# Layer-specific unit order in the pipelined two-layer cross-attention, with the query projections, their drains and nearby PSUM use rescheduled

A Trainium2 kernel in Tile, reviewed for correctness before it was run.

## The reference

~~~python
import numpy as np
import jax
import jax.numpy as jnp
def _softmax(x, axis=-1):
    return jax.nn.softmax(x, axis=axis)
def _gelu(x):
    return jax.nn.gelu(x, approximate=True)
def _silu(x):
    return jax.nn.silu(x)
def _sigmoid(x):
    return jax.nn.sigmoid(x)
def _layernorm(x, axis=-1, eps=1e-05):
    m = jnp.mean(x, axis=axis, keepdims=True)
    v = jnp.var(x, axis=axis, keepdims=True)
    return (x - m) / jnp.sqrt(v + eps)
def _scatter_add(tgt, idx, src, axis=0):
    return tgt.at[idx].add(src)
def _segment_sum(src, seg, n):
    return jax.ops.segment_sum(src, seg, n)
kernel_name = 'mk_xattn_seq_d2_seqx_r4_f7166e'
def setup_inputs(seed: int=0):
    np.random.seed(seed)
    _w = jnp.asarray
    def _rec_inputs():
        import jax
        import jax.numpy as jnp
        _rk = jax.random.key(seed)
        x = -0.0001108 + 0.9999 * jax.random.normal(jax.random.fold_in(_rk, 1), (64, 256, 320), jnp.float32)
        _lenS = 256 - jax.random.randint(jax.random.fold_in(_rk, 7), (64,), 0, max(1, 256 // 4) + 1, jnp.int32)
        _lenS2 = 77 - jax.random.randint(jax.random.fold_in(_rk, 8), (64,), 0, max(1, 77 // 4) + 1, jnp.int32)
        _ctx_2048P = jax.random.normal(jax.random.fold_in(_rk, 11), (64, 16, 512), jnp.float32)
        _ctx_2048c = jax.random.dirichlet(jax.random.fold_in(_rk, 511), 0.3 * jnp.ones((16,), jnp.float32), (64, 77))
        _ctx_2048t = jnp.einsum('bsk,bkd->bsd', _ctx_2048c, _ctx_2048P)
        _ctx_2048t = _ctx_2048t * jax.lax.rsqrt(jnp.mean(jnp.square(_ctx_2048t)) + 1e-12) * 0.953939
        ctx_2048 = -0.000395056 + 1.00006 * (_ctx_2048t + 0.3 * jax.random.normal(jax.random.fold_in(_rk, 611), (64, 77, 512), jnp.float32))
        fside_S_0 = jax.random.uniform(jax.random.fold_in(_rk, 12), (256,), jnp.float32, 0.0, 0.999706)
        return (x, ctx_2048, fside_S_0)
    x, ctx_2048, fside_S_0 = _rec_inputs()
    def _L0_xattn_setup():
        import jax, jax.numpy as jnp
        import numpy as np
        NUM_HEADS = 20
        TEXT_LEN = 77
        IP_SCALE = 1.0
        def _attend(q, k, v, sm_scale):
            scores = jnp.einsum('bhsd,bhld->bhsl', q, k) * sm_scale
            probs = jax.nn.softmax(scores, axis=-1)
            return jnp.einsum('bhsl,bhld->bhsd', probs, v)
        def _split_heads(x, h):
            b, s, c = x.shape
            return x.reshape(b, s, h, c // h).transpose(0, 2, 1, 3)
        def _merge_heads(x):
            b, h, s, d = x.shape
            return x.transpose(0, 2, 1, 3).reshape(b, s, h * d)
        key = jax.random.key(seed)
        ks = jax.random.split(key, 8)
        B, S, C, CC, L = (8, 1024, 320, 512, TEXT_LEN + 4)
        sd_q = 1.0 / np.sqrt(C)
        sd_kv = 1.0 / np.sqrt(CC)
        return {'hidden_states': jax.random.normal(ks[0], (B, S, C), jnp.float32), 'encoder_hidden_states': jax.random.normal(ks[1], (B, L, CC), jnp.float32), 'Wq': jax.random.normal(ks[2], (C, C), jnp.float32) * sd_q, 'Wk': jax.random.normal(ks[3], (C, CC), jnp.float32) * sd_kv, 'Wv': jax.random.normal(ks[4], (C, CC), jnp.float32) * sd_kv, 'Wk_ip': jax.random.normal(ks[5], (C, CC), jnp.float32) * sd_kv, 'Wv_ip': jax.random.normal(ks[6], (C, CC), jnp.float32) * sd_kv, 'Wo': jax.random.normal(ks[7], (C, C), jnp.float32) * sd_q, 'bo': jnp.zeros((C,), jnp.float32)}
    _L0_xattn_all = _L0_xattn_setup()
    _L0_xattn_in = {k: v for k, v in _L0_xattn_all.items() if k in ('Wq', 'Wk', 'Wv', 'Wk_ip', 'Wv_ip', 'Wo', 'bo')}
    del _L0_xattn_all
    def _L1_xattn_setup():
        import jax, jax.numpy as jnp
        import numpy as np
        HEADS = 20
        NUM_TOKENS = 4
        IP_SCALE = 1.0
        SEM_SCALE = 0.5
        RESCALE = 1.0
        EPS = 1e-12
        def _l2norm(x, axis=-1):
            n = jnp.sqrt(jnp.sum(x * x, axis=axis, keepdims=True))
            return x / jnp.maximum(n, EPS)
        key = jax.random.key(seed)
        ks = jax.random.split(key, 10)
        B, S, C = (2, 256, 320)
        T, E = (81, 512)
        inp = {'hidden_states': jax.random.normal(ks[0], (B, S, C), jnp.float32), 'encoder_hidden_states': jax.random.normal(ks[1], (B, T, E), jnp.float32), 'spatial_mask': jax.random.uniform(ks[2], (S,), jnp.float32), 'W_q': jax.random.normal(ks[3], (C, C), jnp.float32) * C ** (-0.5), 'W_k': jax.random.normal(ks[4], (E, C), jnp.float32) * E ** (-0.5), 'W_v': jax.random.normal(ks[5], (E, C), jnp.float32) * E ** (-0.5), 'W_k_ip': jax.random.normal(ks[6], (E, C), jnp.float32) * E ** (-0.5), 'W_v_ip': jax.random.normal(ks[7], (E, C), jnp.float32) * E ** (-0.5), 'W_out': jax.random.normal(ks[8], (C, C), jnp.float32) * C ** (-0.5), 'b_out': jnp.zeros((C,), jnp.float32)}
        return inp
    _L1_xattn_all = _L1_xattn_setup()
    _L1_xattn_in = {k: v for k, v in _L1_xattn_all.items() if k in ('W_q', 'W_k', 'W_v', 'W_k_ip', 'W_v_ip', 'W_out', 'b_out')}
    del _L1_xattn_all
    return {'x': x, 'ctx_2048': ctx_2048, 'fside_S_0': fside_S_0, 'L0_xattn_Wq': _L0_xattn_in['Wq'], 'L0_xattn_Wk': _L0_xattn_in['Wk'], 'L0_xattn_Wv': _L0_xattn_in['Wv'], 'L0_xattn_Wk_ip': _L0_xattn_in['Wk_ip'], 'L0_xattn_Wv_ip': _L0_xattn_in['Wv_ip'], 'L0_xattn_Wo': _L0_xattn_in['Wo'], 'L0_xattn_bo': _L0_xattn_in['bo'], 'L1_xattn_W_q': _L1_xattn_in['W_q'], 'L1_xattn_W_k': _L1_xattn_in['W_k'], 'L1_xattn_W_v': _L1_xattn_in['W_v'], 'L1_xattn_W_k_ip': _L1_xattn_in['W_k_ip'], 'L1_xattn_W_v_ip': _L1_xattn_in['W_v_ip'], 'L1_xattn_W_out': _L1_xattn_in['W_out'], 'L1_xattn_b_out': _L1_xattn_in['b_out']}
def reference(x, ctx_2048, fside_S_0, L0_xattn_Wq, L0_xattn_Wk, L0_xattn_Wv, L0_xattn_Wk_ip, L0_xattn_Wv_ip, L0_xattn_Wo, L0_xattn_bo, L1_xattn_W_q, L1_xattn_W_k, L1_xattn_W_v, L1_xattn_W_k_ip, L1_xattn_W_v_ip, L1_xattn_W_out, L1_xattn_b_out):
    import jax
    import jax.numpy as jnp
    def _L0_xattn_ref(hidden_states, encoder_hidden_states, Wq, Wk, Wv, Wk_ip, Wv_ip, Wo, bo):
        import jax, jax.numpy as jnp
        import numpy as np
        NUM_HEADS = 20
        TEXT_LEN = 77
        IP_SCALE = 1.0
        def _attend(q, k, v, sm_scale):
            scores = jnp.einsum('bhsd,bhld->bhsl', q, k) * sm_scale
            probs = jax.nn.softmax(scores, axis=-1)
            return jnp.einsum('bhsl,bhld->bhsd', probs, v)
        def _split_heads(x, h):
            b, s, c = x.shape
            return x.reshape(b, s, h, c // h).transpose(0, 2, 1, 3)
        def _merge_heads(x):
            b, h, s, d = x.shape
            return x.transpose(0, 2, 1, 3).reshape(b, s, h * d)
        residual = hidden_states
        B, S, C = hidden_states.shape
        H = NUM_HEADS
        D = C // H
        sm_scale = 1.0 / jnp.sqrt(jnp.asarray(D, hidden_states.dtype))
        text = encoder_hidden_states[:, :TEXT_LEN, :]
        ip = encoder_hidden_states[:, TEXT_LEN:, :]
        q = _split_heads(hidden_states @ Wq.T, H)
        k = _split_heads(text @ Wk.T, H)
        v = _split_heads(text @ Wv.T, H)
        out_text = _merge_heads(_attend(q, k, v, sm_scale))
        k_ip = _split_heads(ip @ Wk_ip.T, H)
        v_ip = _split_heads(ip @ Wv_ip.T, H)
        out_ip = _merge_heads(_attend(q, k_ip, v_ip, sm_scale))
        out = out_text + IP_SCALE * out_ip
        out = out @ Wo.T + bo
        return out + residual
    def _L1_xattn_ref(hidden_states, encoder_hidden_states, spatial_mask, W_q, W_k, W_v, W_k_ip, W_v_ip, W_out, b_out):
        import jax, jax.numpy as jnp
        import numpy as np
        HEADS = 20
        NUM_TOKENS = 4
        IP_SCALE = 1.0
        SEM_SCALE = 0.5
        RESCALE = 1.0
        EPS = 1e-12
        def _l2norm(x, axis=-1):
            n = jnp.sqrt(jnp.sum(x * x, axis=axis, keepdims=True))
            return x / jnp.maximum(n, EPS)
        B, S, C = hidden_states.shape
        H = HEADS
        Dh = C // H
        attn_scale = Dh ** (-0.5)
        residual = hidden_states
        text_ehs = encoder_hidden_states[:, :-NUM_TOKENS]
        ip_ehs = encoder_hidden_states[:, -NUM_TOKENS:]
        def heads(x):
            return x.reshape(B, -1, H, Dh).transpose(0, 2, 1, 3)
        q = heads(hidden_states @ W_q)
        k_t = heads(text_ehs @ W_k)
        v_t = heads(text_ehs @ W_v)
        scores_t = jnp.einsum('bhsd,bhtd->bhst', q, k_t) * attn_scale
        probs_t = jax.nn.softmax(scores_t, axis=-1)
        text_out = jnp.einsum('bhst,bhtd->bhsd', probs_t, v_t)
        text_out = text_out.transpose(0, 2, 1, 3).reshape(B, S, C)
        k_ip = heads(ip_ehs @ W_k_ip)
        v_ip = heads(ip_ehs @ W_v_ip)
        attn_scores = jnp.einsum('bhsd,bhnd->bhsn', q, k_ip) * attn_scale
        qsem = jnp.einsum('bhst,bte->bhse', probs_t, text_ehs)
        qsem = _l2norm(qsem)
        ip_n = _l2norm(ip_ehs)
        sem = jnp.einsum('bhse,bne->bhsn', qsem, ip_n)
        sem = jax.lax.stop_gradient(sem)
        fused = attn_scores + SEM_SCALE * sem
        probs_ip = jax.nn.softmax(fused, axis=-1)
        probs_ip = probs_ip * spatial_mask[None, None, :, None]
        ip_out = jnp.einsum('bhsn,bhnd->bhsd', probs_ip, v_ip)
        ip_out = ip_out.transpose(0, 2, 1, 3).reshape(B, S, C)
        out = text_out + IP_SCALE * ip_out
        out = out @ W_out + b_out
        out = out + residual
        return out / RESCALE
    x = _L0_xattn_ref(x, ctx_2048, L0_xattn_Wq, L0_xattn_Wk, L0_xattn_Wv, L0_xattn_Wk_ip, L0_xattn_Wv_ip, L0_xattn_Wo, L0_xattn_bo)
    x = _L1_xattn_ref(x, ctx_2048, fside_S_0, L1_xattn_W_q, L1_xattn_W_k, L1_xattn_W_v, L1_xattn_W_k_ip, L1_xattn_W_v_ip, L1_xattn_W_out, L1_xattn_b_out)
    return x
_drawn_inputs = setup_inputs
def setup_inputs(seed=0):
    import zlib
    import numpy as np
    out = dict(_drawn_inputs(seed))
    spreads = {'L0_xattn_bo': (0.0, 0.1), 'L1_xattn_b_out': (0.0, 0.1)}
    factors = {}
    for name, (base, spread) in spreads.items():
        noise = np.random.default_rng([zlib.crc32(name.encode()), seed]).standard_normal(out[name].shape)
        drawn = base * np.exp(spread * noise) if base else spread * noise
        out[name] = jnp.asarray(drawn.astype(out[name].dtype))
    for name, factor in factors.items():
        out[name] = (out[name] * factor).astype(out[name].dtype)
    return out
~~~

## The kernel before

This version passed the check below.

Parts that the change does not touch are left out, as marked.

~~~python
from contextlib import ExitStack
import concourse.bass as bass
import concourse.tile as tile
from concourse import mybir
from concourse.masks import make_identity
from concourse._compat import with_exitstack
F32 = mybir.dt.float32
AF = mybir.ActivationFunctionType
ALU = mybir.AluOpType
AX = mybir.AxisListType
PSUM = bass.MemoryType.PSUM
H = 20
D = 16
C = 320
E = 512
S = 256
T = 77
NIP = 4
TT = T - NIP
P = 128
KE = E // P
PAD = 32
CP = H * PAD
HALF = 64
GV = T + D + 1
M = 64
GR = GV - M
R0, R1 = T - M, TT - M
QR = 32
SLOTS = H + 4
UNITS = ((0, 0), (0, 1), (1, 0), (1, 1), (2, 0))
PLACES = (0, 24, 8, 32, 16)
HT = H - 4
NU = 2 * len(UNITS)
LAG = NU + 3
SCALE = D**-0.5
SEM = 0.5
EPS = 1e-12
def keep_order(tc, first):
    before = {}
    kept = {mybir.EngineType.PE, mybir.EngineType.Activation, mybir.EngineType.DVE, mybir.EngineType.Pool}
    for n, ins in enumerate(list(tc.nc.cur_bb.bb.instructions)):
        if ins.engine not in kept and not (ins.engine == mybir.EngineType.SP and n < first):
            continue
        if ins.engine in before:
            tc.add_manual_dep(
# ... lines 47 to 52 left out
def tile_two_cross_attentions(ctx: ExitStack, tc: tile.TileContext, a: dict, out: bass.AP):
    nc = tc.nc
    x_in, c_in, cip_in = a["x"], a["ctx"], a["ctx_ip"]
    NB = x_in.shape[1] // S
    NP = NB // 2
    S2 = 2 * S
    const = ctx.enter_context(tc.tile_pool(name="const", bufs=1))
    big = ctx.enter_context(tc.tile_pool(name="big", bufs=2))
    sp = ctx.enter_context(tc.tile_pool(name="sp", bufs=2))
    small = ctx.enter_context(tc.tile_pool(name="small", bufs=4))
    psc = ctx.enter_context(tc.tile_pool(name="psc", bufs=1, space=PSUM))
    dram = ctx.enter_context(tc.tile_pool(name="dram", bufs=1, space=bass.MemoryType.DRAM))
    ptr = ctx.enter_context(tc.tile_pool(name="ptr", bufs=2, space=PSUM))
    pms = ctx.enter_context(tc.tile_pool(name="pms", bufs=2, space=PSUM))
    def load_chan(name, queue):
        w = const.tile([P, 4, C], F32, tag=name, name=name)
        nc.vector.memset(w[HALF:, 2, :], 0.0)
        nc.vector.memset(w[:HALF, 3, :], 0.0)
        queue.dma_start(w[:, :2, :], a[name][: 2 * P, :].rearrange("(i p) c -> p i c", p=P))
        for b in range(2):
            queue.dma_start(w[b * HALF : (b + 1) * HALF, 2 + b, :], a[name][2 * P :, :])
        return w
    def load_out(name, queue):
        w = const.tile([P, 4, C], F32, tag=name, name=name)
        nc.vector.memset(w[HALF:, 2, :], 0.0)
        nc.vector.memset(w[:HALF, 3, :], 0.0)
        rows = a[name].rearrange("(h d) c -> h d c", d=PAD)[:, :D, :]
        for i in range(2):
            queue.dma_start(w[:, i, :], rows[8 * i : 8 * i + 8])
        for b in range(2):
            queue.dma_start(w[b * HALF : (b + 1) * HALF, 2 + b, :], rows[HT:])
        return w
    def load_ctx_weight(name, queue, into=None):
        w = const.tile([P, KE, C], F32, tag=name, name=name) if into is None else into
        queue.dma_start(w, a[name].rearrange("(k p) c -> p k c", p=P))
        return w
    def load_bias(name, queue):
        w = const.tile([P, 3], F32, tag=name, name=name)
        queue.dma_start(w[:, :2], a[name][: 2 * P, :].rearrange("(i p) o -> p (i o)", p=P))
        for b in range(2):
            queue.dma_start(w[b * HALF : (b + 1) * HALF, 2:], a[name][2 * P :, :])
        return w
    cts, xts = {}, {}
    def load_context(p):
        ct = cts[p] = big.tile([P, KE, 2, T], F32, tag="ct", name=f"ct{p}", bufs=3)
# ... lines 98 to 101 left out
    def channels(tag, name, bufs):
        t = big.tile([P, 2 * S2 + S], F32, tag=tag, name=name, bufs=bufs)
# ... lines 104 to 112 left out
    def load_rows(i):
        r0 = i * P
        n = min(P, NB * T - r0)
        cf = cfs[i] = sp.tile([P, KE, P], F32, tag="cf", name=f"cf{i}")
# ... lines 117 to 119 left out
    wk = [const.tile([P, KE, 2 * P], F32, tag=f"wk{l}", name=f"wk{l}") for l in range(2)]
    wk_last = const.tile([P, KE, P], F32, tag="wk_last", name="wk_last")
# ... lines 122 to 132 left out
    wkip = big.tile([P, KE, C], F32, tag="x", name="wkip", bufs=4)
    wvip = big.tile([P, KE, C], F32, tag="x", name="wvip", bufs=4)
    cip = big.tile([P, 2 * S2 + S], F32, tag="aT1", name="cip", bufs=1)
    cip = cip[:, : KE * NIP * NB].rearrange("p (k t) -> p k t", k=KE)
    smask = const.tile([P, 2], F32, tag="smask", name="smask")
# ... lines 138 to 151 left out
    ident = const.tile([P, P], F32, tag="ident", name="ident")
    make_identity(nc, ident)
    ones = const.tile([P, P], F32, tag="ones", name="ones")
    nc.vector.memset(ones, 1.0)
    def blocks(name, rows, n, width):
        m = const.tile([P, n], F32, tag=name, name=name)
# ... lines 158 to 173 left out
    rest1 = const.tile([P, 4, 2], F32, tag="rest1", name="rest1")
# ... lines 175 to 183 left out
    gv = [const.tile([P, 3, 4, GV], F32, tag=f"gv{b}", name=f"gv{b}") for b in range(2)]
    gr = [const.tile([P, 3, 2, GR], F32, tag=f"gr{b}", name=f"gr{b}") for b in range(2)]
# ... lines 186 to 191 left out
    v_rest = [const.tile([P, C], F32, tag=f"v_rest{b}", name=f"v_rest{b}") for b in range(2)]
    g_rest = [const.tile([P, R0], F32, tag=f"g_rest{b}", name=f"g_rest{b}") for b in range(2)]
    for t in (*v_rest, *g_rest):
        nc.vector.memset(t, 0.0)
    parts1 = [const.tile([P, 5, 2, M], F32, tag=f"parts1{i}", name=f"parts1{i}") for i in range(3)]
    for t in parts1:
        nc.vector.memset(t[:, 4], 0.0)
    vip_rows = dram.tile([NIP * NB, C], F32, tag="vip_rows", name="vip_rows")
    v_rows = {}
    kipT = const.tile([P, 3, NIP * NB], F32, tag="kipT", name="kipT")
    rip = const.tile([P, NIP * NB], F32, tag="rip", name="rip")
    def image_keys(i):
        ps = pms.tile([P, 512], F32, tag="ms", name=f"kip_ps{i}")
# ... lines 205 to 211 left out
    def image_rows():
        for r0 in range(0, NIP * NB, P):
            n = min(P, NIP * NB - r0)
            ps = pms.tile([P, 512], F32, tag="ms", name=f"vip_ps{r0}")
# ... lines 216 to 219 left out
            rows = small.tile([P, C], F32, tag="vm", name=f"vip_rows{r0}", bufs=1)
            nc.scalar.copy(rows[:n], ps[:n, :C])
            nc.sync.dma_start(vip_rows[r0 : r0 + n, :], rows[:n])
    def image_norms():
        sq = wkip.rearrange("p k c -> p (k c)")[:, : KE * NIP * NB].rearrange("p (k t) -> p k t", k=KE)
        nc.vector.tensor_mul(sq, cip, cip)
        ps = pms.tile([P, 512], F32, tag="ms", name="ss_ps")
# ... lines 227 to 232 left out
    def keys(l, p, i):
        nt = (T, TT)[l]
        if i == 0:
            kTs[l] = big.tile([P, 2, 2, T], F32, tag=f"kT{l}", name=f"kT{l}_{p}", bufs=1)
        ps = pms.tile([P, 512], F32, tag="ms", name=f"k_ps{l}_{p}_{i}")
# ... lines 238 to 243 left out
    def last_keys(p):
        ps = pms.tile([P, 512], F32, tag="ms", name=f"kl_ps{p}")
# ... lines 246 to 248 left out
        for l in range(2):
            nt = (T, TT)[l]
            kl = kls[l, p] = big.tile([P, 2, T], F32, tag=f"kl{l}", name=f"kl{l}_{p}", bufs=1 + l)
# ... lines 252 to 259 left out
    def keys_by_head(l, p, b):
        kbd = kbds[l, b] = big.tile([P, 3, 2, T], F32, tag=f"kbd{l}", name=f"kbd{l}_{p}_{b}")
# ... lines 262 to 268 left out
    def value_rows(i, l):
        n = min(P, NB * T - i * P)
        if l == 0:
            stage[i] = sp.tile([P, 2, C], F32, tag="vs", name=f"vs{i}", bufs=1)
        ps = pms.tile([P, 512], F32, tag="ms", name=f"v_ps{l}_{i}")
# ... lines 274 to 276 left out
        if l:
            v_rows[i] = dram.tile([P, 2, C], F32, tag="v_rows", name=f"v_rows{i}", bufs=8)
            nc.sync.dma_start(v_rows[i][:n], stage[i][:n])
            if (i + 2) * P < NB * T:
                load_rows(i + 2)
    def from_rows(to, l, p, b, t0, t1):
        r0 = (2 * p + b) * T
        at, end = r0 + t0, r0 + t1
# ... lines 285 to 292 left out
    def values(l, p, b):
        nt = (T, TT)[l]
        rem = nt - M
        vm = small.tile([P, C], F32, tag="vm", name=f"vm{l}_{p}_{b}", bufs=1)
        vr = v_rest[b] if l else small.tile([8 * rem, C], F32, tag="vr", name=f"vr{p}_{b}", bufs=1)
# ... lines 298 to 303 left out
    def place_values(l, p, b):
# ... lines 305 to 335 left out
        v0, vr0 = v0s[b] = (
            small.tile([P, H // 2, 2, D], F32, tag="v0", name=f"v0_{p}_{b}", bufs=2),
            small.tile([8 * rem, SLOTS, D], F32, tag="vr0", name=f"vr0_{p}_{b}", bufs=2),
# ... lines 339 to 355 left out
    def image_values(p, b):
        n, r0 = HT * NIP, (2 * p + b) * NIP
        vip = vips[p, b] = big.tile([n, 2 * P], F32, tag="vip", name=f"vip{p}_{b}", bufs=3)
# ... lines 359 to 364 left out
    def last_image_values(p, b):
        r0 = (2 * p + b) * NIP
        v = vips[p, b, "last"] = small.tile([P, NIP, HALF], F32, tag="vlast", name=f"vlast{p}_{b}", bufs=1)
        nc.sync.dma_start(v, vip_rows[r0 : r0 + NIP, 2 * P :].unsqueeze(0).broadcast_to([P, NIP, HALF]))
    grams = {}
    def gram(p, b):
        ct = cts[p]
        ps = pms.tile([P, 512], F32, tag="ms", name=f"g_ps{p}_{b}")
        for k in range(KE):
            nc.tensor.matmul(ps[:TT, :T], ct[:, k, b, :TT], ct[:, k, b, :], start=(k == 0), stop=(k == KE - 1))
        r = rip[:TT, (2 * p + b) * NIP : (2 * p + b + 1) * NIP]
        g = small.tile([P, T], F32, tag="gram", name=f"gram{p}_{b}", bufs=2)
        rows = small.tile([TT, R0], F32, tag="gram_rest", name=f"gram_rest{p}_{b}", bufs=2)
        nc.scalar.copy(g[:M, :M], ps[:M, :M])
        nc.scalar.copy(rows, ps[:TT, M:T])
        nc.gpsimd.tensor_mul(rows[:, R1:], rows[:, R1:], r)
        nc.gpsimd.tensor_scalar_mul(g[:M, M:TT], rows[:M, :R1], 2.0)
# ... lines 382 to 398 left out
    def halves(name, w, src):
        main, last = src
        ps = [pms.tile([P, 2, S], F32, tag="ms", name=f"{name}_{b}") for b in range(2)]
        for b in range(2):
            for k in range(2):
                for m in range(2):
                    nc.tensor.matmul(
                        ps[b][:, m, :], w[:, k, m * P : (m + 1) * P], main[:, k, b * S : (b + 1) * S],
                        start=(k == 0 and m == 0), stop=False,
                    )
        def rest():
            for m in range(2):
                for b in range(2):
                    rows = slice(b * HALF, (b + 1) * HALF)
                    nc.tensor.matmul(
                        ps[b][:, m, :], w[rows, 2 + b, m * P : (m + 1) * P], last[rows, :],
                        start=False, stop=(m == 1),
                    )
            return ps
        return rest
    held = {}
    def queries(l, p, m):
        main, last = xts[p]
        ps = pms.tile([P, 512], F32, tag="ms", name=f"q_ps{l}_{p}_{m}")
        if m < 2:
            q = qs[l, p, m] = big.tile([P, S2], F32, tag=f"q{l}{m}", name=f"q{l}_{p}_{m}", bufs=1)
            c = slice(m * P, (m + 1) * P)
            for i in range(2):
                nc.tensor.matmul(ps, wq[l][:, i, c], main[:, i, :], start=(i == 0), stop=False)
            for b in range(2):
                nc.tensor.matmul(ps[:, b * S : (b + 1) * S], wq[l][:, 2 + b, c], last, start=False, stop=(b == 1))
            nc.scalar.copy(q, ps)
            return
        to = [ps[s * HALF : (s + 1) * HALF, :S].rearrange("p (b t) -> p b t", b=2) for s in range(2)]
        for i in range(2):
            for s in range(2):
                nc.tensor.matmul(
                    to[s], wq[l][:, i, C - HALF :],
                    main[:, i, :].rearrange("p (b s t) -> p b s t", b=2, s=2)[:, :, s, :],
                    start=(i == 0), stop=False,
                )
        for b in range(2):
            for s in range(2):
                nc.tensor.matmul(
                    to[s][:, b, :], wq[l][:, 2 + b, C - HALF :], last[:, s * P : (s + 1) * P],
                    start=False, stop=(b == 1),
                )
        q = qs[l, p, 2] = big.tile([P, 2, P], F32, tag=f"q{l}2", name=f"q{l}_{p}_2", bufs=1)
        nc.scalar.copy(q.rearrange("p b t -> p (b t)"), ps[:, :S])
    def first_queries(p):
        rest = halves(f"q_ps0_{p}", wq[0], xts[p])
        def end():
            ps = rest()
            q = big.tile([P, 2, S2], F32, tag="q0", name=f"q0_{p}")
            for m in range(2):
                qs[0, p, m] = q[:, m, :]
            return [lambda b=b: nc.scalar.copy(q[:, :, b * S : (b + 1) * S], ps[b]) for b in range(2)]
        held["q"] = end
    def project(l, p):
        rest = halves(f"o_ps{l}_{p}", wo[l], aTs[l, p])
        def end():
            ps = rest()
            def out_of(m):
                to = xts[p][0][:, m, :]
                for b in range(2):
                    t = to[:, b * S : (b + 1) * S]
                    nc.vector.scalar_tensor_tensor(t, ps[b][:, m, :], bo[l][:, m : m + 1], t, ALU.add, ALU.add)
                if l:
                    nc.sync.dma_start(out[m * P : (m + 1) * P, p * S2 : (p + 1) * S2], to)
            return [lambda m=m: out_of(m) for m in range(2)]
        held["o"] = end
    def project_last(l, p):
        (main, last), to = aTs[l, p], xts[p][1]
        ps = pms.tile([P, 512], F32, tag="ms", name=f"o_ps{l}_{p}_2")[:, :S]
        c0, t0 = 2 * P, p * S2
        for k in range(3):
            for b in range(2):
                nc.tensor.matmul(
                    ps[b * HALF : (b + 1) * HALF, :], wo[l][:, k + b * (k == 2), c0:],
                    main[:, k, b * S : (b + 1) * S] if k < 2 else last, start=(k == 0), stop=(k == 2),
                )
        nc.vector.scalar_tensor_tensor(to, ps, bo[l][:, 2:], to, ALU.add, ALU.add)
        if l:
            for b in range(2):
                nc.sync.dma_start(out[c0:, t0 + b * S : t0 + (b + 1) * S], to[b * HALF : (b + 1) * HALF, :])
    stats = {}
    ws, pts = {}, {}
    def eight(t, u):
        return t[:, PLACES[u] : PLACES[u] + 8].rearrange("p (r e) ... -> p r e ...", e=2)
    SEM0 = 4 * T
    def scores(ps, start, stop, l, p, b, u):
        part, s = UNITS[u]
        q, kbd, t0 = qs[l, p, part], kbds[l, b], b * S + s * P
        for r in range(4):
            rows = slice(r * QR, (r + 1) * QR)
            nc.tensor.matmul(
                ps[:, r, 2 * T * l : 2 * T * (l + 1)], q[rows, b, :] if part == 2 else q[rows, t0 : t0 + P],
                kbd[rows, part].rearrange("p e t -> p (e t)"), start=start, stop=stop,
            )
    def shifted(ps, l, p, b, u):
        nt = (T, TT)[l]
        name = f"{l}_{p}_{b}{u}"
        if l and u == 0:
            stats[p, b] = (
                small.tile([P, 2 * H, NIP], F32, tag="att", name=f"att{p}_{b}", bufs=3),
                big.tile([P, 2 * H, NIP + D + 1], F32, tag="sums", name=f"sums{p}_{b}", bufs=3),
                small.tile([P, 2 * H], F32, tag="nrm", name=f"nrm{p}_{b}", bufs=3),
            )
        sc = ps[:, :, 2 * T * l : 2 * T * (l + 1)].rearrange("p r (e t) -> p r e t", t=T)
        mx = small.tile([P, 4, 2], F32, tag="mx", name=f"mx{name}")
        nc.vector.tensor_reduce(mx, sc[:, :, :, :nt], AX.X, ALU.max)
        w = ws[l] = sp.tile([P, 4, 2, T], F32, tag=f"w{l}", name=f"w{name}", bufs=2 - l)
# ... lines 511 to 513 left out
    def exponential(l, g, p, b, u):
        w = ws[l]
        if not l:
            nc.scalar.activation(w, w, AF.Exp, scale=SCALE)
            return
        two = ws[l] = parts1[g % 3]
        nc.scalar.activation(two[:, :4].rearrange("p (e a) j t -> p (a j) e t", e=2), w[:, :, :, :M], AF.Exp, scale=SCALE)
# ... lines 521 to 524 left out
    def rests(two):
        r = two[:, 4].rearrange("p j (a c) -> p (j a) c", c=QR)
        return r[:, :, : 2 * R1].rearrange("p r (e t) -> p r e t", e=2)
    def normalize(g):
        w = ws[0]
        sm = small.tile([P, 4, 2], F32, tag="sm", name=f"sm{g}")
        nc.vector.tensor_reduce(sm, w, AX.X, ALU.add)
        nc.vector.reciprocal(sm, sm)
        two = ws[0] = sp.tile([P, 8 * T], F32, tag="parts0", name=f"parts0_{g}")
        w, sm = (t.rearrange("p j g ... -> p (j g) ...") for t in (w, sm))
        for t0, t1 in ((0, M), (M, T)):
            nc.gpsimd.tensor_tensor(
                two[:, 8 * t0 : 8 * t1].rearrange("p (h t) -> p h t", h=8), w[:, :, t0:t1],
                sm.unsqueeze(2).broadcast_to([P, 8, t1 - t0]), ALU.mult,
            )
    def transposed(l, p, b, u, w):
        n = P if l else 8 * R0
        part, s = UNITS[u]
        flat = w.rearrange("p i j t -> p (i j t)") if l else w
        ps = ptr.tile([P, 4, P], F32, tag="tr", name=f"tr{l}_{p}_{b}{u}")
        pr = ptr.tile([P, 4, P], F32, tag="tr", name=f"rtr{l}_{p}_{b}{u}")
        for i in range(4):
            nc.tensor.transpose(ps[:, i, :], flat[:, i * P : (i + 1) * P], ident)
        nc.tensor.transpose(pr[:n, 0, :], flat[:, 4 * P : 4 * P + n], ident)
        if l:
            pts[1] = (
                sp.tile([P, 4, P], F32, tag="pt1", name=f"pt1_{p}_{b}_{u}"),
                sp.tile([n, P], F32, tag="pr1", name=f"pr1_{p}_{b}_{u}"),
            )
            nc.scalar.copy(pts[1][0], ps)
            nc.scalar.copy(pts[1][1], pr[:n, 0, :])
            return
        if part == 2:
            pt, rt = pts[0, 2, b] = (
                sp.tile([P, 2, S], F32, tag="pt2", name=f"pt2_{p}_{b}"),
                sp.tile([n, P], F32, tag="pr2", name=f"pr2_{p}_{b}"),
            )
            nc.scalar.copy(
                pt.rearrange("p l (s t) -> p s l t", s=2), ps.rearrange("p (s l) t -> p s l t", s=2)
            )
            nc.scalar.copy(rt, pr[:n, 0, :])
            return
        if s == 0:
            pts[0, part] = (
                sp.tile([P, 4, S], F32, tag="pt0", name=f"pt0_{p}_{b}_{part}"),
                sp.tile([n, S], F32, tag="pr0", name=f"pr0_{p}_{b}_{part}"),
            )
        pt, rt = pts[0, part]
        nc.scalar.copy(pt[:, :, s * P : (s + 1) * P], ps)
        nc.scalar.copy(rt[:, s * P : (s + 1) * P], pr[:n, 0, :])
    def keep_busy(n, pool=ptr, tag="tr"):
        if n:
            ps = pool.tile([P, 4, P], F32, tag=tag, name=f"busy{len(busy)}")
            busy.append(n)
            for i in range(n):
                nc.tensor.transpose(ps[:, i % 4, :], ident, ident)
    busy = []
    def semantics(ps, start, stop, p, b, u, rows):
        part, _ = UNITS[u]
        pt, rt = rows
        for i in range(4):
            for j in range(2):
                half_rows = slice(j * M, (j + 1) * M)
                at = SEM0 + i // 2 * GV
                nc.tensor.matmul(
                    ps[:, i % 2 * 2 + j, at : at + GV], pt[half_rows, i, :], gv[b][half_rows, part, i, :],
                    start=start and i < 2, stop=False,
                )
        for r in range(4):
            quarter = slice(r * QR, (r + 1) * QR)
            nc.tensor.matmul(
                ps[:, r, SEM0 : SEM0 + 2 * GV].rearrange("p (e d) -> p e d", d=GV)[:, :, M:],
                rt[quarter, :], gr[b][quarter, part], start=False, stop=stop,
            )
    def by_block(ps):
        return ps[:, :, SEM0 : SEM0 + 2 * GV].rearrange("p r (e t) -> p r e t", t=GV)
    def weighted(ps, p, b, u, w):
        sm = by_block(ps)
        prod = sp.tile([P, 4, 2, TT], F32, tag="prod", name=f"prod{p}_{b}{u}", bufs=1)
# ... lines 604 to 606 left out
        nc.vector.tensor_tensor(prod[:, :, :, M:], sm[:, :, :, M:TT], rests(w), ALU.mult)
        return prod
    def attend(p, b, part):
        if (0, p) not in aTs:
            aTs[0, p] = channels("aT0", f"aT0_{p}", 1)
        main, last = aTs[0, p]
        ps = pms.tile([P, 2, S], F32, tag="ms", name=f"pv{p}_{b}_{part}")
        both = b == 1 and part == 1
        def heads(to, b, pair, pt, start):
            nc.tensor.matmul(
                to, v0s[b][0][:, pair].rearrange("p e d -> p (e d)"), pt, start=start, stop=False
            )
        def rest(to, b, slot, rt, stop):
            nc.tensor.matmul(
                to, v0s[b][1][:, slot : slot + 2].rearrange("p e d -> p (e d)"), rt, start=False, stop=stop
            )
        rows = [slice(j * PAD, (j + 1) * PAD) for j in range(4)]
        pt, rt = pts[0, part]
        for j in range(4):
            heads(ps[rows[j], 0, :], b, 4 * part + j, pt[:, j, :], True)
        for j in range(4):
            rest(ps[rows[j], 0, :], b, 2 * (4 * part + j), rt, not both)
        if both:
            for j in range(4):
                heads(ps[rows[j], 1, :], j // 2, 8 + j % 2, pts[0, 2, j // 2][0][:, j % 2, :], False)
            for s in range(2):
                for j in range(4):
                    rest(
                        ps[rows[j], 1, s * P : (s + 1) * P], j // 2, HT + 4 * s + 2 * (j % 2),
                        pts[0, 2, j // 2][1], s == 1,
                    )
        nc.scalar.copy(main[:, part, b * S : (b + 1) * S], ps[:, 0, :])
        if both:
            nc.scalar.copy(last, ps[:, 1, :])
    lasts = {}
    def text_output(p, b):
        sums = stats[p, b][1]
        rec = small.tile([P, 2 * H], F32, tag="rec", name=f"rec{p}_{b}", bufs=2)
        nc.vector.reciprocal(rec, sums[:, :, NIP + D])
        an = big.tile([P, 2, HT, D], F32, tag="an", name=f"an{p}_{b}", bufs=1)
        if b == 0:
            lasts[p] = big.tile([P, 2, 2, H - HT, D], F32, tag="an_last", name=f"an_last{p}", bufs=1)
        by_head(an, lasts[p][:, :, b], sums[:, :, NIP : NIP + D], rec)
        return an
    def text_transposed(p, b):
        an = made["an"]
        if b == 0:
            aTs[1, p] = channels("aT1", f"aT1_{p}", 1)
        main = aTs[1, p][0]
        for s in range(2):
            ps = ptr.tile([P, 4, P], F32, tag="tr", name=f"atr{p}_{b}{s}")
            t = an[:, s].rearrange("p h d -> p (h d)")
            for i in range(2):
                nc.tensor.transpose(ps[:, i, :], t[:, i * P : (i + 1) * P], ident)
            t0 = b * S + s * P
            nc.scalar.copy(main[:, :, t0 : t0 + P], ps[:, :2])
    def last_image_outputs(p, b):
        v = vips[p, b, "last"].rearrange("p t (h d) -> p t h d", d=D)
        w, to = weights[p, b, "last"], lasts[p][:, :, b]
        part = [P, 2, H - HT, D]
        for t in range(NIP):
            prod = small.tile(part, F32, tag="ip_last", name=f"ip_last{p}_{b}{t}", bufs=1)
            nc.gpsimd.tensor_tensor(
                prod, v[:, t].unsqueeze(1).broadcast_to(part), w[:, :, :, t].unsqueeze(3).broadcast_to(part), ALU.mult
            )
            nc.gpsimd.tensor_add(to, to, prod)
    def last_transposed(p):
        ps = pms.tile([P, 512], F32, tag="ms", name=f"ltr{p}")
# ... lines 675 to 679 left out
    one = const.tile([P, 1], F32, tag="one", name="one")
    def by_head(to, last, t, factor):
        n = t.shape[2]
        for out, at in ((to[:, 0], 0), (last, HT), (to[:, 1], H + 4)):
# ... lines 684 to 694 left out
    def image_least(p, b):
        total = stats[p, b][1][:, :, NIP + D]
        t = least[p, b] = small.tile([P, 2 * H], F32, tag="least", name=f"least{p}_{b}", bufs=1)
# ... lines 698 to 705 left out
    def image_scores(p, b):
        att, sums, r = stats[p, b]
        num = nums[p, b] = small.tile(full, F32, tag="num", name=f"num{p}_{b}", bufs=2)
# ... lines 709 to 711 left out
    def image_shifted(p, b):
        num = nums[p, b]
        most = small.tile([P, 2 * H], F32, tag="most", name=f"most{p}_{b}", bufs=1)
# ... lines 715 to 718 left out
    def image_weights(p, b):
        num = nums[p, b]
        m = small.tile([P, 2, H], F32, tag="imx", name=f"imx{p}_{b}", bufs=1)
# ... lines 722 to 725 left out
        to = weights[p, b] = small.tile([P, 2, HT, NIP], F32, tag="iw", name=f"iw{p}_{b}", bufs=2)
        last = weights[p, b, "last"] = small.tile(
            [P, 2, H - HT, NIP], F32, tag="iw_last", name=f"iw_last{p}_{b}", bufs=1
        )
        by_head(to, last, num, r)
    weights = {}
    def image_transposed(p):
        n = HT * NIP
        ps = ptr.tile([P, 4, P], F32, tag="tr", name=f"itr{p}")
        for b in range(2):
            w = weights[p, b].rearrange("p s h t -> p s (h t)")
            for s in range(2):
                nc.tensor.transpose(ps[:n, 2 * b + s, :], w[:, s], ident)
        wT = big.tile([n, S2], F32, tag="iwT", name=f"iwT{p}", bufs=1)
        nc.scalar.copy(wT, ps[:n].rearrange("p j t -> p (j t)"))
        return wT
    def image_attend(p):
        wT = made["wT"]
        both = [pms.tile([P, 512], F32, tag="ms", name=f"ipv{p}_{i}") for i in range(2)]
        for b in range(2):
            for i in range(2):
                rows = slice(i * QR, (i + 1) * QR)
                nc.tensor.matmul(
                    both[i][:, b * S : (b + 1) * S], vips[p, b][rows, i * P : (i + 1) * P],
                    wT[rows, b * S : (b + 1) * S], start=True, stop=True,
                )
        def out_of(i):
            main = aTs[1, p][0]
            if p == NP - 1:
                nc.vector.tensor_add(main[:, i, :], both[i], main[:, i, :])
                return
            nc.scalar.copy(t[:, i, :], both[i])
            if i:
                nc.gpsimd.tensor_add(main, t, main)
        t = big.tile([P, 2, S2], F32, tag="ip_out", name=f"ip_out{p}", bufs=1)
        return [lambda i=i: out_of(i) for i in range(2)]
    made = {}
    def fillers(k, p):
        f = ([], [], [], [])
        def add(half, q, fn, *args):
            if 0 <= q < NP:
                f[half].append((fn, args))
        if k == 0:
            if p == 0:
# ... lines 770 to 777 left out
            add(2, p - 1, values, 1, p - 1, 0)
        elif k == 1:
            if p == 0:
                for l in range(2):
                    add(l, p, value_rows, 1, l)
                add(1, p, place_values, 0, p, 0)
            add(0, p, queries, 0, p, 2)
            add(1, p - 1, project, 0, p - 1)
            add(1, p - 2, last_image_values, p - 2, 0)
            add(1, p - 1, place_gram, 0)
            add(1, p, keys_by_head, 0, p, 1)
            add(1, p - 1, keys_by_head, 1, p - 1, 0)
        elif k == 2:
            if p == 0:
                for i in range(2):
                    add(0, p, keys, 1, p, i)
            add(0, p - 1, project_last, 0, p - 1)
            add(1, p + 1, load_x, p + 1)
            add(1, p - 1, queries, 1, p - 1, 0)
            add(1, p - 1, place_values, 1, p - 1, 0)
            add(1, p, values, 0, p, 1)
        elif k == 3:
            add(0, p + 1, load_context, p + 1)
            add(0, p - 1, queries, 1, p - 1, 2)
            if p == 0:
                add(1, p, image_keys, 0)
            add(1, p - 1, queries, 1, p - 1, 1)
            add(1, p, place_values, 0, p, 1)
            add(1, p - 1, keys_by_head, 1, p - 1, 1)
        elif k == 4:
            if p == 0:
                add(0, p, image_keys, 1)
            else:
                add(0, p, keys, 1, p, 0)
            add(1, p - 1, values, 1, p - 1, 1)
            add(1, p - 2, last_image_outputs, p - 2, 0)
            add(1, p + 1, first_queries, p + 1)
        elif k == 5:
            if p == 0:
                add(0, p, image_keys, 2)
            add(0, p + 1, keys, 0, p + 1, 0)
            add(1, p - 1, gram, p - 1, 1)
            add(2, p - 2, text_transposed, p - 2, 1)
            add(1, p - 2, last_image_values, p - 2, 1)
        elif k == 6:
            while len(made_rows) * P < min(NB, 2 * (p + 2)) * T:
                rows_todo.extend((len(made_rows), l) for l in range(2))
                made_rows.append(rows_todo[-1])
            for n in range(len(rows_todo) // 2):
                add(0, p, value_rows, *rows_todo.pop(0))
            if p == 0:
                add(0, p, image_norms)
            else:
                add(1, p, keys, 1, p, 1)
            add(1, p, place_image_keys, p)
        elif k == 7:
            add(0, p + 1, keys, 0, p + 1, 1)
            add(1, p + 1, last_keys, p + 1)
            add(1, p - 2, lambda: made.update(wT=image_transposed(p - 2)))
            add(1, p - 2, last_image_outputs, p - 2, 1)
            add(1, p - 1, image_values, p - 1, 0)
            if p == 0:
                add(1, p, image_rows)
        elif k == 8:
# ... lines 842 to 847 left out
            add(1, p - 2, last_transposed, p - 2)
            add(3, p - 2, lambda: held.update(i=lambda: image_attend(p - 2)))
        else:
            add(0, p - 2, project, 1, p - 2)
            add(1, p + 1, values, 0, p + 1, 0)
            for b in range(2):
                add(1, p - 1, place_image_values, p - 1, b)
        return f
    rows_todo, made_rows = [], [0, 1]
    def unit(g):
        return (g // NU, g % NU // len(UNITS), g % len(UNITS)) if 0 <= g < NP * NU else None
    for i in range(2):
        keys(0, 0, i)
    last_keys(0)
    keys_by_head(0, 0, 0)
    first_queries(0)
    for fn in held.pop("q")():
        fn()
    def sums_out(ps):
        nc.scalar.copy(eight(stats[before1[:2]][1], before1[2]), by_block(ps)[:, :, :, TT:])
        if ends:
            image_least(*before1[:2])
    last0 = last1 = before1 = None
    later, early, middle = {}, {}, {}
    for g in range(NP * NU + LAG + 12):
        p, k = divmod(g, NU)
        first, second, third, begin = fillers(k, p)
        if g == NU + 3:
            in_order = len(nc.cur_bb.bb.instructions)
        load_more(g)
        now = [unit(g), unit(g - LAG)]
        ps = prod = None
        for fn, args in early.pop(g, ()):
            fn(*args)
        drains = [fn for what in ("q", "o") if what in held for fn in held.pop(what)()]
        if now[0] or now[1] or before1:
            ps = psc.tile([P, 4, 512], F32, tag="sc", name=f"sc{g}")
            todo = []
            if before1:
                todo.append((semantics, (*before1[:3], before1[4])))
            for l in range(2):
                if now[l]:
                    todo.append((scores, (l, *now[l])))
            for n, (fn, args) in enumerate(todo):
                fn(ps, n == 0, n == len(todo) - 1, *args)
        for fn, args in begin:
            fn(*args)
        if "i" in held:
            drains += held.pop("i")()
        for fn in drains:
            fn()
        ends = before1 and before1[2] == len(UNITS) - 1
        for l in range(2):
            if now[l]:
                shifted(ps, l, *now[l])
        if g in middle:
            fn, args = middle.pop(g)
            fn(*args)
        new1 = None
        if last1:
            transposed(1, *last1)
            new1 = (*last1, pts[1])
        if now[0] and k != 5:
            exponential(0, g, *now[0])
        if before1:
            prod = weighted(ps, *before1[:4])
        if g - NP * NU in (18, 19):
            keep_busy(6)
        for fn, args in first:
            fn(*args)
        if before1 and k == 8:
            sums_out(ps)
        if last0:
            transposed(0, *last0)
        idle = g - NP * NU
        if idle > 2:
            keep_busy(14 if now[1] else {13: 12, 14: 16, 15: 14, 16: 16, 17: 16}.get(idle, 0))
        if idle == 17:
            fn, args = second.pop(0)
            fn(*args)
            keep_busy(8)
        if now[0] and k == 5:
            exponential(0, g, *now[0])
        if before1 and k != 8:
            sums_out(ps)
        if now[1]:
            exponential(1, g, *now[1])
        if now[0]:
            normalize(g)
        for fn, args in later.pop(g, ()):
            fn(*args)
        if before1:
            q, b, u = before1[:3]
            nc.vector.tensor_reduce(eight(stats[q, b][2], u), prod, AX.X, ALU.add)
            if ends:
                image_squares(q, b)
                made["an"] = text_output(q, b)
                later[g + 1] = [(image_scores, (q, b))]
                middle[g + 2] = (image_shifted, (q, b))
                later[g + 2] = [(image_exponential, (q, b))]
                early[g + 3] = [(image_weights, (q, b))]
        for fn, args in second:
            fn(*args)
        if last0:
            q, b, u, _ = last0
            if u == 1 or u == len(UNITS) - 1:
                attend(q, b, int(u > 1))
        for fn, args in third:
            fn(*args)
        if g in (6, 7, 9, 10, 18, 19) or -6 <= idle <= -2:
            keep_busy(8, pms, "ms")
        if ends:
            image_norm(*before1[:2])
        last0 = (*now[0], ws[0]) if now[0] else None
        before1 = new1
        last1 = (*now[1], ws[1]) if now[1] else None
    keep_order(tc, in_order)
def kernel(**inputs):
# ... lines 966 to 972 left out
    def padded(w):
        rows = np.zeros((H, PAD, C), w.dtype)
        rows[:, :D] = w.reshape(H, D, C)
        return rows.reshape(CP, C)
    laid = {
        "x": given["x"].reshape(nb * S, C).T,
# ... lines 979 to 993 left out
    }
    nc = bacc.Bacc("TRN2", target_bir_lowering=False, num_devices=1)
    arrays, aps = {}, {}
    for name, v in laid.items():
        v = np.ascontiguousarray(v)
        arrays[f"in_{name}_dram"] = v
        aps[name] = nc.dram_tensor(
            f"in_{name}_dram", v.shape, mybir.dt.from_np(v.dtype), kind="ExternalInput"
        ).ap()
    out = nc.dram_tensor("out_0_dram", (C, nb * S), F32, kind="ExternalOutput").ap()
# ... lines 1004 to 1006 left out
    got = r.results[0]["out_0_dram"]
    return np.ascontiguousarray(got.T).reshape(nb, S, C)
~~~

## The change

Layer 1 now starts each batch with the unit holding the last four heads, so `UNITS` becomes one table per layer and `PLACES` is permuted to match. The wide layer-1 queries can then be projected one trip later, through the same split `halves` path that layer 0 uses, and the narrow part becomes `last_queries` with a deferred tail. Drains are issued ahead of the scores, `project` moves to an earlier filler slot, one `attend` output moves to the transpose PSUM pool, and one more `sums_out` is issued early. The aim is to keep TensorE supplied with work that does not wait on the layer-0 output.

~~~diff
--- before.py
+++ after.py
@@ -27,12 +27,13 @@
 GR = GV - M
 R0, R1 = T - M, TT - M
 QR = 32
 SLOTS = H + 4
-UNITS = ((0, 0), (0, 1), (1, 0), (1, 1), (2, 0))
-PLACES = (0, 24, 8, 32, 16)
+UNITS = (((0, 0), (0, 1), (1, 0), (1, 1), (2, 0)), ((2, 0), (0, 0), (0, 1), (1, 0), (1, 1)))
+BU = len(UNITS[0])
+PLACES = (16, 0, 24, 8, 32)
 HT = H - 4
-NU = 2 * len(UNITS)
+NU = 2 * BU
 LAG = NU + 3
 SCALE = D**-0.5
 SEM = 0.5
 EPS = 1e-12
@@ -416,43 +417,36 @@
                     )
             return ps
         return rest
     held = {}
-    def queries(l, p, m):
+    def last_queries(l, p):
         main, last = xts[p]
-        ps = pms.tile([P, 512], F32, tag="ms", name=f"q_ps{l}_{p}_{m}")
-        if m < 2:
-            q = qs[l, p, m] = big.tile([P, S2], F32, tag=f"q{l}{m}", name=f"q{l}_{p}_{m}", bufs=1)
-            c = slice(m * P, (m + 1) * P)
-            for i in range(2):
-                nc.tensor.matmul(ps, wq[l][:, i, c], main[:, i, :], start=(i == 0), stop=False)
-            for b in range(2):
-                nc.tensor.matmul(ps[:, b * S : (b + 1) * S], wq[l][:, 2 + b, c], last, start=False, stop=(b == 1))
-            nc.scalar.copy(q, ps)
-            return
+        ps = pms.tile([P, 512], F32, tag="ms", name=f"q_ps{l}_{p}_2")
         to = [ps[s * HALF : (s + 1) * HALF, :S].rearrange("p (b t) -> p b t", b=2) for s in range(2)]
         for i in range(2):
             for s in range(2):
                 nc.tensor.matmul(
                     to[s], wq[l][:, i, C - HALF :],
                     main[:, i, :].rearrange("p (b s t) -> p b s t", b=2, s=2)[:, :, s, :],
                     start=(i == 0), stop=False,
                 )
-        for b in range(2):
-            for s in range(2):
-                nc.tensor.matmul(
-                    to[s][:, b, :], wq[l][:, 2 + b, C - HALF :], last[:, s * P : (s + 1) * P],
-                    start=False, stop=(b == 1),
-                )
-        q = qs[l, p, 2] = big.tile([P, 2, P], F32, tag=f"q{l}2", name=f"q{l}_{p}_2", bufs=1)
-        nc.scalar.copy(q.rearrange("p b t -> p (b t)"), ps[:, :S])
-    def first_queries(p):
-        rest = halves(f"q_ps0_{p}", wq[0], xts[p])
+        def rest():
+            for b in range(2):
+                for s in range(2):
+                    nc.tensor.matmul(
+                        to[s][:, b, :], wq[l][:, 2 + b, C - HALF :], last[:, s * P : (s + 1) * P],
+                        start=False, stop=(b == 1),
+                    )
+            q = qs[l, p, 2] = big.tile([P, 2, P], F32, tag=f"q{l}2", name=f"q{l}_{p}_2", bufs=1)
+            nc.scalar.copy(q.rearrange("p b t -> p (b t)"), ps[:, :S])
+        return rest
+    def queries(l, p):
+        rest = halves(f"q_ps{l}_{p}", wq[l], xts[p])
         def end():
             ps = rest()
-            q = big.tile([P, 2, S2], F32, tag="q0", name=f"q0_{p}")
+            q = big.tile([P, 2, S2], F32, tag=f"q{l}", name=f"q{l}_{p}", bufs=2 - l)
             for m in range(2):
-                qs[0, p, m] = q[:, m, :]
+                qs[l, p, m] = q[:, m, :]
             return [lambda b=b: nc.scalar.copy(q[:, :, b * S : (b + 1) * S], ps[b]) for b in range(2)]
         held["q"] = end
     def project(l, p):
         rest = halves(f"o_ps{l}_{p}", wo[l], aTs[l, p])
@@ -486,9 +480,9 @@
     def eight(t, u):
         return t[:, PLACES[u] : PLACES[u] + 8].rearrange("p (r e) ... -> p r e ...", e=2)
     SEM0 = 4 * T
     def scores(ps, start, stop, l, p, b, u):
-        part, s = UNITS[u]
+        part, s = UNITS[l][u]
         q, kbd, t0 = qs[l, p, part], kbds[l, b], b * S + s * P
         for r in range(4):
             rows = slice(r * QR, (r + 1) * QR)
             nc.tensor.matmul(
@@ -538,9 +532,9 @@
                 sm.unsqueeze(2).broadcast_to([P, 8, t1 - t0]), ALU.mult,
             )
     def transposed(l, p, b, u, w):
         n = P if l else 8 * R0
-        part, s = UNITS[u]
+        part, s = UNITS[l][u]
         flat = w.rearrange("p i j t -> p (i j t)") if l else w
         ps = ptr.tile([P, 4, P], F32, tag="tr", name=f"tr{l}_{p}_{b}{u}")
         pr = ptr.tile([P, 4, P], F32, tag="tr", name=f"rtr{l}_{p}_{b}{u}")
         for i in range(4):
@@ -579,9 +573,9 @@
             for i in range(n):
                 nc.tensor.transpose(ps[:, i % 4, :], ident, ident)
     busy = []
     def semantics(ps, start, stop, p, b, u, rows):
-        part, _ = UNITS[u]
+        part, _ = UNITS[1][u]
         pt, rt = rows
         for i in range(4):
             for j in range(2):
                 half_rows = slice(j * M, (j + 1) * M)
@@ -609,9 +603,10 @@
     def attend(p, b, part):
         if (0, p) not in aTs:
             aTs[0, p] = channels("aT0", f"aT0_{p}", 1)
         main, last = aTs[0, p]
-        ps = pms.tile([P, 2, S], F32, tag="ms", name=f"pv{p}_{b}_{part}")
+        pool, tag = (pms, "ms") if b or part else (ptr, "tr")
+        ps = pool.tile([P, 2, S], F32, tag=tag, name=f"pv{p}_{b}_{part}")
         both = b == 1 and part == 1
         def heads(to, b, pair, pt, start):
             nc.tensor.matmul(
                 to, v0s[b][0][:, pair].rearrange("p e d -> p (e d)"), pt, start=start, stop=False
@@ -780,10 +775,9 @@
             if p == 0:
                 for l in range(2):
                     add(l, p, value_rows, 1, l)
                 add(1, p, place_values, 0, p, 0)
-            add(0, p, queries, 0, p, 2)
-            add(1, p - 1, project, 0, p - 1)
+            add(0, p - 1, project, 0, p - 1)
             add(1, p - 2, last_image_values, p - 2, 0)
             add(1, p - 1, place_gram, 0)
             add(1, p, keys_by_head, 0, p, 1)
             add(1, p - 1, keys_by_head, 1, p - 1, 0)
@@ -792,17 +786,18 @@
                 for i in range(2):
                     add(0, p, keys, 1, p, i)
             add(0, p - 1, project_last, 0, p - 1)
             add(1, p + 1, load_x, p + 1)
-            add(1, p - 1, queries, 1, p - 1, 0)
+            add(1, p - 1, lambda: made.update(q=last_queries(1, p - 1)))
+            add(2, p - 1, lambda: made["q"]())
             add(1, p - 1, place_values, 1, p - 1, 0)
             add(1, p, values, 0, p, 1)
         elif k == 3:
             add(0, p + 1, load_context, p + 1)
-            add(0, p - 1, queries, 1, p - 1, 2)
+            add(0, p, lambda: last_queries(0, p)())
             if p == 0:
                 add(1, p, image_keys, 0)
-            add(1, p - 1, queries, 1, p - 1, 1)
+            add(1, p - 1, queries, 1, p - 1)
             add(1, p, place_values, 0, p, 1)
             add(1, p - 1, keys_by_head, 1, p - 1, 1)
         elif k == 4:
             if p == 0:
@@ -810,9 +805,9 @@
             else:
                 add(0, p, keys, 1, p, 0)
             add(1, p - 1, values, 1, p - 1, 1)
             add(1, p - 2, last_image_outputs, p - 2, 0)
-            add(1, p + 1, first_queries, p + 1)
+            add(1, p + 1, queries, 0, p + 1)
         elif k == 5:
             if p == 0:
                 add(0, p, image_keys, 2)
             add(0, p + 1, keys, 0, p + 1, 0)
@@ -854,14 +849,14 @@
                 add(1, p - 1, place_image_values, p - 1, b)
         return f
     rows_todo, made_rows = [], [0, 1]
     def unit(g):
-        return (g // NU, g % NU // len(UNITS), g % len(UNITS)) if 0 <= g < NP * NU else None
+        return (g // NU, g % NU // BU, g % BU) if 0 <= g < NP * NU else None
     for i in range(2):
         keys(0, 0, i)
     last_keys(0)
     keys_by_head(0, 0, 0)
-    first_queries(0)
+    queries(0, 0)
     for fn in held.pop("q")():
         fn()
     def sums_out(ps):
         nc.scalar.copy(eight(stats[before1[:2]][1], before1[2]), by_block(ps)[:, :, :, TT:])
@@ -879,8 +874,11 @@
         ps = prod = None
         for fn, args in early.pop(g, ()):
             fn(*args)
         drains = [fn for what in ("q", "o") if what in held for fn in held.pop(what)()]
+        for fn in drains:
+            fn()
+        drains = []
         if now[0] or now[1] or before1:
             ps = psc.tile([P, 4, 512], F32, tag="sc", name=f"sc{g}")
             todo = []
             if before1:
@@ -895,9 +893,9 @@
         if "i" in held:
             drains += held.pop("i")()
         for fn in drains:
             fn()
-        ends = before1 and before1[2] == len(UNITS) - 1
+        ends = before1 and before1[2] == BU - 1
         for l in range(2):
             if now[l]:
                 shifted(ps, l, *now[l])
         if g in middle:
@@ -914,9 +912,9 @@
         if g - NP * NU in (18, 19):
             keep_busy(6)
         for fn, args in first:
             fn(*args)
-        if before1 and k == 8:
+        if before1 and k in (1, 8):
             sums_out(ps)
         if last0:
             transposed(0, *last0)
         idle = g - NP * NU
@@ -927,9 +925,9 @@
             fn(*args)
             keep_busy(8)
         if now[0] and k == 5:
             exponential(0, g, *now[0])
-        if before1 and k != 8:
+        if before1 and k not in (1, 8):
             sums_out(ps)
         if now[1]:
             exponential(1, g, *now[1])
         if now[0]:
@@ -949,9 +947,9 @@
         for fn, args in second:
             fn(*args)
         if last0:
             q, b, u, _ = last0
-            if u == 1 or u == len(UNITS) - 1:
+            if u == 1 or u == BU - 1:
                 attend(q, b, int(u > 1))
         for fn, args in third:
             fn(*args)
         if g in (6, 7, 9, 10, 18, 19) or -6 <= idle <= -2:
~~~

## The check

The check is the build for the chip, then a run in the instruction-level simulator with its race detector on. The run must end, and the outputs must be finite and agree with the reference within bounds. The ways it can end:

A. it passes
B. a data race: two accesses to the same memory (SBUF, PSUM or DRAM) that nothing orders, a PSUM bank conflict among them
C. a semaphore race: a wait that different increments can meet, or an increment or clear that is not ordered with a wait and can change what the wait sees
D. deadlock or hang: instructions wait on each other for ever, whether the build finds the cycle, the simulator stops, or the run times out
E. NaN or inf turns up in an output or on the way
F. wrong values: finite, but they differ from the reference by more than the check allows
G. a read of memory that was never written or still holds another tile's data, or an access out of bounds
H. the build refuses the kernel: no space, an operand or instruction that the hardware rules do not allow, or a check of the builder such as low-precision accumulation
I. the chip stops the program with an error

## The review, before the run

**Unit tables.** Old layer-1 pairs were (0,0)→0, (0,1)→24, (1,0)→8, (1,1)→32, (2,0)→16. The new layer-1 row with `PLACES = (16, 0, 24, 8, 32)` gives the same map. In the lines shown, `eight` indexes only the layer-1 statistics. `scores` and `transposed` use `UNITS[l]`, and `semantics` uses `UNITS[1]`. Layer 0 keeps its order, so the `u == 1` and `u == BU - 1` tests before `attend` still hold.

**Query readiness.** LAG is 13, so layer-1 unit u=0 of pair p-1 is scored at k=3, and u=1 at k=4.
- Part 2 is needed at k=3. `last_queries(1, p - 1)` starts in the second list at k=2, and `made["q"]()` finishes it in the third list of k=2.
- Part 0 is needed at k=4. `queries(1, p - 1)` is issued at k=3, and its `end` runs at the top of k=4. The new drain loop emits both copies before `scores`; with the old drain position the scores would have been emitted first.
- Layer-0 part 2 is needed at k=4 and is made in the first list at k=3.
- The input x is ready: `project(0, p - 1)` drains at the top of k=2 and `project_last` runs in the first list, both ahead of the layer-1 queries.

**Query buffers.** `q1` has one slot. Its last reader is the k=2 score of the next pair, and its next writer comes at k=4. `q12` is last read at k=8 and rewritten at k=2. `q02` is last read at k=9 and rewritten at k=3. `q0` keeps two slots. One [P,2,512] tile replaces two [P,512] tiles, so SBUF use is equal.

**PSUM slots, the likeliest deadlock.** psc takes four banks, ptr two and pms two. `halves` holds both `ms` slots until the next trip, so no other `ms` tile may be first written in between.
- k=1: `project` now sits in the first list. After it come `place_gram`, `keys_by_head` and vector work, with no visible `ms` tile. The second-list items already followed `project` before the change. `attend` does not run at k=1, because `last0` has u=0.
- k=2: the project tiles drain, `project_last` opens and closes one, and `last_queries` holds one. `attend(b=0, part=0)` uses `tr`, where transposes close their tiles in place.
- k=3: `last_queries(0, p)()` closes its tile before `queries` takes both. `place_values` and `keys_by_head` follow, and the allocations shown in them are SBUF only. `attend` does not run.
- k=4 to 5 and k=9 to 0 hold as before.
- `keep_busy(8, pms, "ms")` never runs with a pair held: g=6, 7, 9, 10, 18, 19 have none. In the last pair (k=4 to 8), `queries(0, NP)` is not added.

**held["q"].** It is set at k=3, popped at k=4, set again in the second list at k=4 and popped at k=5, so nothing is overwritten.

**aT0, one slot.** `project` and `project_last` finish reading by the first list of k=2; the new pair's first `attend` write comes later in that trip.

**attend in `tr`.** [P,2,256] fp32 is 2 KiB, the same bank size as [P,4,128]. Each 32-row quadrant starts with `start=True`, and only the written half is copied.

**Accumulation.** In `halves`, only k=0, m=0 carries `start`. As the Trainium skill's PSUM page states, that clears the written bits of the whole bank in the quadrants written, so m=1 overwrites and later matmuls add. `last_queries` starts each 64-row half separately, and `attend` works in another bank meanwhile.

**Operands.** `halves` reads `w[rows, 2 + b]` against `last[rows]`, which matches `load_chan` for either layer.

**sums_out at k=1.** It still runs in the same trip, before the single `sc` tile is reused. k=1 is never an `ends` trip.

**Least trusted.** The omitted bodies of `place_gram`, `place_values` and `keys_by_head` deserve the least trust. Part 2 of `gv`, `gr` and `kbd` is now consumed four trips earlier within a batch. None of these functions takes a part argument, and the visible calls precede first use (`kbd` k=1 against k=3, `gv` k=1 and k=2 against k=5). For b=1 some calls are in omitted filler lines, but part 0 already had to be ready at that trip.

Chances: A 89%, B 1%, C 0.5%, D 4%, E 0.5%, F 2.5%, G 1%, H 1.3%, I 0.2%.

Forecast: A.

## The result

The version passed the check. It also gave the right result on a Trainium2 chip.

## An earlier try

An earlier version of this change read memory that it had not written, or went out of bounds:

~~~text
RuntimeError: Attempt to read data for sbuf tensor q1_0_1091 (id: 174) accessed memory that's uninitialized
~~~

From that version to this one:

~~~diff
--- before.py
+++ after.py
@@ -869,18 +869,21 @@
         first, second, third, begin = fillers(k, p)
         if g == NU + 3:
             in_order = len(nc.cur_bb.bb.instructions)
         load_more(g)
         now = [unit(g), unit(g - LAG)]
         ps = prod = None
         for fn, args in early.pop(g, ()):
             fn(*args)
         drains = [fn for what in ("q", "o") if what in held for fn in held.pop(what)()]
+        for fn in drains:
+            fn()
+        drains = []
         if now[0] or now[1] or before1:
             ps = psc.tile([P, 4, 512], F32, tag="sc", name=f"sc{g}")
             todo = []
             if before1:
                 todo.append((semantics, (*before1[:3], before1[4])))
             for l in range(2):
                 if now[l]:
                     todo.append((scores, (l, *now[l])))
             for n, (fn, args) in enumerate(todo):
~~~

## Which parts matter

Each of these was run through the same check:

- the change without its part at lines 490 to 583 (from `part, s = UNITS[u]`) of the kernel before: was refused by the build ("ValueError: too many values to unpack (expected 2) /   line 1003, in kernel: tile_two_cross_attentions(tc, aps, out) /   line 890, in tile_two_cross_attentions: fn(ps, n == 0, n == len(todo) - 1, *args)")

## Why

The order of the query copies and the scores decides this version, and the earlier try shows it.

**Copies before scores.** With `LAG = NU + 3` = 13, trip g works on layer-1 unit g - 13. Pair 0 has unit 0 at g=13 and unit 1 at g=14. `UNITS[1][1]` is `(0, 0)`, so g=14 is the first trip whose scores read the wide layer-1 queries. `queries(1, p - 1)` is issued in the second list at k=3, which is g=13 for that pair. At the top of g=14, `held.pop(what)()` calls `end`, which emits the remaining matmuls, makes the tile, fills `qs[l, p, m]` and returns two deferred copies.

In the earlier try those copies were emitted only after the scores. The Python lookup succeeded, so the build accepted the kernel, but the score matmuls came first in code order and had no earlier write to wait for. The simulator reported `sbuf tensor q1_0_1091` as uninitialized, which fits the name `f"q{l}_{p}"` for l=1, p=0. The passing version differs only by the added loop `for fn in drains: fn()` ahead of the score tile and by `drains = []`.

Layer 0 never showed this. For pairs after the first, its wide queries are issued at k=4 and drained at k=5, and are first read at the next pair's k=0; pair 0's are drained before the loop.

**Per-layer table.** `scores`, `transposed` and `semantics` must index the layer first. Without that part, the build stopped with "too many values to unpack (expected 2)" at the call `fn(ps, n == 0, n == len(todo) - 1, *args)`. `UNITS[0]` is then a row of five units. That run shows only that the pieces belong together.

**Places.** Layer 1 keeps its old pairs: `(2, 0)` to 16, `(0, 0)` to 0, `(0, 1)` to 24, `(1, 0)` to 8, `(1, 1)` to 32. With the old `PLACES` beside the new row, statistics would land under other heads, finite but wrong. This was not run.

**Narrow queries.** Layer-1 part 2 is scored first at k=3. `last_queries(1, p - 1)` opens in the second list of k=2, and `made["q"]()` copies it out in the third list. Its inputs are ready, because `project` drains at the top of k=2 and `project_last` runs in the first list.

**Single slots.** The wide `q1` tile of pair p is last read at g = 10p + 22 (k=2, unit 9) and rewritten at g = 10p + 24 (k=4). `q12` is last read at k=8 (unit 5) and rewritten at k=2. `aT0` is last read by `project_last` at k=2, before that trip's `attend` writes the new pair's tile.

**PSUM pairs.** `halves` holds both `ms` slots until the next trip's drain. `project` is now issued in the first list of k=1, and no visible `ms` tile follows it there. `value_rows` at k=1 exists only for p=0, when `project` is not added. At k=3, `last_queries(0, p)()` finishes its tile before `queries` takes the pair. An `ms` tile opened while a pair was held would need a slot whose release comes later in code order, and `keep_order` holds TensorE to that order, so it would be a deadlock over slots. This was not run.

**What stays open.** No run isolates the `attend` move to `ptr`, the extra early `sums_out` at k=1, or the new `project` position. With `attend` left in `pms`, `last_queries` would hold only one of two slots, so by count it would still fit; this was not run. Nothing shown gives the timing gain. The omitted bodies are covered only by the pass.

## On a chip

The version also gave the right result on a Trainium2 chip, so little is left open for these inputs. The Trainium skill's PSUM page says written bits persist from earlier kernels and that wrong group flags raise no error; the visible groups here clear their bits first, and the chip result agrees with that for the state the run met, without showing every starting state.

## The review in hindsight

The forecast was right. The deciding step was the count under query readiness: part 0 needed at k=4, issued at k=3, with copies emitted "before `scores`; with the old drain position the scores would have been emitted first." The earlier try failed on a read of the layer-1 query tile for pair 0, which is what that sentence predicts for the old position.

One small gap is the line "k=4 to 5 and k=9 to 0 hold as before", which gives no count. The trips listed there also leave out k=8, where `image_attend` takes both `ms` slots and its drains are emitted in the same trip, before `last_transposed` opens an `ms` tile in the second list and before `project(1, p - 2)` takes the pair in the first list of k=9. The line holds in the code shown, but k=8 deserved that check, because the change rewrites the `drains` list that `image_attend` joins.

## What to carry to other kernels

When work is moved so that its first reader falls in the trip where a deferred tail runs, compare the code order of the copy itself with the reader. A tile that has been made and entered in a table need not be written yet, and the build here accepted the read. When a shared table gains an index per layer, change every user of it together, and where its order changes, permute the tables read beside it to match.
